# A change to a kernel

A Trainium2 kernel in raw Bass. Each change is traced through the code before it is run; then its result is given, and at the end why.

## The inputs

From the reference program:

~~~python
kernel_name = 'mk_prb_d1_jaxref_r8_bd8a87'
~~~

The reference program's inputs, by name, type and shape:

~~~text
L0_attn_x: float32 [8, 512, 128]
L0_attn_W1q: float32 [128, 128]
L0_attn_b1q: float32 [128]
L0_attn_W2q: float32 [128, 128]
L0_attn_b2q: float32 [128]
L0_attn_W1k: float32 [128, 128]
L0_attn_b1k: float32 [128]
L0_attn_W2k: float32 [128, 128]
L0_attn_b2k: float32 [128]
L0_attn_W1v: float32 [128, 128]
L0_attn_b1v: float32 [128]
L0_attn_W2v: float32 [128, 128]
L0_attn_b2v: float32 [128]
L0_attn_ln_w: float32 [128]
L0_attn_ln_b: float32 [128]
L0_ffn_Ws1: float32 [128, 512]
L0_ffn_bs1: float32 [512]
L0_ffn_Ws2: float32 [256, 128]
L0_ffn_bs2: float32 [128]
L0_ffn_We1: float32 [12, 128, 768]
L0_ffn_be1: float32 [12, 768]
L0_ffn_We2: float32 [12, 384, 128]
L0_ffn_be2: float32 [12, 128]
L0_ffn_Wr: float32 [128, 12]
L0_ffn_br: float32 [12]
~~~

## The kernel

This version passes the check below. Parts that the changes do not touch are left out, as marked.

~~~python
import concourse.bass as bass
from concourse import mybir
from contextlib import ExitStack
P = 128
BATCH, SEQ, D = 8, 512, 128
TOKENS = BATCH * SEQ
TPB = SEQ // P
TILES = TOKENS // P
E, TOP = 12, 2
HS, HR = 2 * D, 3 * D
CS, CR = HS // P, HR // P
SLOTS = 256
SUB = SLOTS // P
EXPERT_TILES = (TOP * TOKENS + E * (SLOTS - 1)) // SLOTS
ALL_SLOTS = EXPERT_TILES * SLOTS
SUBTILES = ALL_SLOTS // P
EPS = 1e-5
INV_SCALE = 1.0 / float(128 * 256) ** 0.5
INV_TAU = 1.0 / 1.5
MASKED = -3.0e38
ASSIGN = TOP * TILES
ET = E * TILES
PAIRS = BATCH // 2
E_PAIRS = EXPERT_TILES // 2
CHUNK = 16
INV_STEPS = ASSIGN // CHUNK
RING = 2
WEIGHT_RING = 4
E_TURNS = (EXPERT_TILES - 2) // WEIGHT_RING
C_ID = 0
C_MASK = C_ID + P
C_BEFORE = C_MASK + SEQ
C_REV = C_BEFORE + P
C_TILE = C_REV + ET
C_IOTA = C_TILE + EXPERT_TILES * E
C_TOKEN = C_IOTA + P
C_ALL = C_TOKEN + ASSIGN
B_1 = 0
B_2 = 3
B_S1 = 5
B_ALL = B_S1 + 2 * CS
R_BR = 0
R_B2V = R_BR + E
R_LNW = R_B2V + D
R_LNB = R_LNW + D
R_BS2 = R_LNB + D
R_ALL = R_BS2 + D
W1_ALL = 2 * HR + 2 * CR
W2_ALL = CR * D + D
def block_kernel(nc, x, w1, w2, ws1, ws2, expert1, expert2, wr, consts, bias_cols, bias_rows, out):
    fp32, fp32r, fp16 = mybir.dt.float32, mybir.dt.float32r, mybir.dt.float16
    i32, u32 = mybir.dt.int32, mybir.dt.uint32
    ALU, ACT, AX = mybir.AluOpType, mybir.ActivationFunctionType, mybir.AxisListType
    ds = bass.ds
    x_tiled = x.rearrange("b (t p) d -> p (b t) d", p=P)
    out_tiled = out.rearrange("b (t p) d -> p (b t) d", p=P)
    xn_rows = nc.dram_tensor("xn_rows", [TOKENS, D], fp32, kind="Internal").ap()
    slot_y = nc.dram_tensor("slot_y", [ALL_SLOTS, D], fp32, kind="Internal").ap()
# ... lines 59 to 63 left out
    with ctx:
        def sb(name, shape, dt=fp32):
            return ctx.enter_context(nc.sbuf_tensor(name, shape, dt))
        def sem(name):
            return ctx.enter_context(nc.semaphore(name))
        def sems(*names):
            return [sem(n) for n in names]
# ... lines 71 to 73 left out
        kT_all = sb("kT_all", [P, TOKENS])
        v_all = sb("v_all", [P, TILES, D])
        acc = sb("acc", [P, TILES, D])
        on_all = x_all
# ... lines 78 to 85 left out
        bcol = sb("bcol", [P, B_ALL])
# ... lines 87 to 95 left out
        half_neg = sb("half_neg", [P, TILES])
# ... lines 97 to 106 left out
        first = sb("first", [P, TILES])
# ... lines 108 to 112 left out
        slot = sb("slot", [P, TOP, TILES], u32)
# ... lines 114 to 117 left out
        weight = sb("weight", [P, TOP, TILES])
        h_sb = sb("h_sb", [P, 2, SEQ])
        kT_st = h_sb
        gate_sb = sb("gate_sb", [P, 2, SEQ])
# ... lines 122 to 136 left out
        e2_sb = [xnT_st[:, 0, :], xnT_st[:, 1, :], spare[:, 0:W2_ALL], spare[:, W2_ALL:2 * W2_ALL]]
        idx_st = sb("idx_st", [P, 2, SUB], u32)
        xs_sb = xn_st[:, :, 0:SUB, :]
        xsT_hi, xsT_lo = sb("xsT_hi", [P, 2, SLOTS], fp32r), sb("xsT_lo", [P, 2, SLOTS], fp32r)
        egate = gate_sb[:, :, 0:SLOTS]
        ys_sb = h_sb[:, 0, :].rearrange("p (u s d) -> p u s d", u=2, d=D)
        o_stats = sb("o_stats", [P, 2 * TPB, 6])
        o_mean, o_rstd, o_shift, o_var_eps, o_diff = (sb(n, [P, 2 * TPB]) for n in ("o_mean", "o_rstd", "o_shift", "o_var_eps", "o_diff"))
        y_st = scratch[:, 0:2 * TOP * SEQ].rearrange("p (u k t d) -> p u k t d", u=2, k=TOP, d=D)
        yidx_st = sb("yidx_st", [P, 2, TOP, TPB], u32)
        bank = [ctx.enter_context(nc.psum_tensor(f"bank{i}", [P, 512], fp32)) for i in range(8)]
        const_in, bias_in, w_in = sems("const_in", "bias_in", "w_in")
        x_in = [sem(f"x_in{q}") for q in range(4)]
        set_up, cast, w_high, w_low = sems("set_up", "cast", "w_high", "w_low")
        a_stat, a_step, a_var, a_rstd, a_shift = sems("a_stat", "a_step", "a_var", "a_rstd", "a_shift")
        a_xn, a_xn_act, a_tr, a_st, a_hi, a_lo, a_lg = sems("a_xn", "a_xn_act", "a_tr", "a_st", "a_hi", "a_lo", "a_lg")
        a_keep = sems("a_keep0", "a_keep1")
        b_h, b_gelu, b_o, b_evac = sems("b_h", "b_gelu", "b_o", "b_evac")
        r_step, r_taken, r_rank, r_slot, r_split, r_owner, r_gap, r_exp = sems(
            "r_step", "r_taken", "r_rank", "r_slot", "r_split", "r_owner", "r_gap", "r_exp")
        i_st, i_high, i_mm, i_done, i_map = sems("i_st", "i_high", "i_mm", "i_done", "i_map")
        e_x, e_st = (sems(f"{n}0", f"{n}1") for n in ("e_x", "e_st"))
        e_w1, e_w2 = ([sem(f"{n}{k}") for k in range(WEIGHT_RING)] for n in ("e_w1", "e_w2"))
        e_idx, e_tr, e_xhi, e_xlo, e_whi, e_wlo = sems("e_idx", "e_tr", "e_xhi", "e_xlo", "e_whi", "e_wlo")
        e_g, e_a, e_gate, e_act, e_y, e_yev = sems("e_g", "e_a", "e_gate", "e_act", "e_y", "e_yev")
        e_side, wait_holder = sems("e_side", "wait_holder")
        c_k, c_s, c_mask, c_o, c_stat, c_step, c_var, c_rstd, c_shift, c_on = sems(
            "c_k", "c_s", "c_mask", "c_o", "c_stat", "c_step", "c_var", "c_rstd", "c_shift", "c_on")
        d_g, d_a, d_gate, d_act, d_y, d_acc = sems("d_g", "d_a", "d_gate", "d_act", "d_y", "d_acc")
        gathered = sems("gathered0", "gathered1")
        f_idx, f_weight, f_w, f_res, f_scaled, f_y0, f_done, stored = sems(
            "f_idx", "f_weight", "f_w", "f_res", "f_scaled", "f_y0", "f_done", "stored")
        B_ITEMS, D_ITEMS = 3 * BATCH, CS * BATCH
        def expert_tile(i, n):
            return WEIGHT_RING * i + n, n % WEIGHT_RING, i + n // WEIGHT_RING, WEIGHT_RING // 2 * i + n // 2
        SIDE_PAIRS = TILES // 2
        QT = TILES // 4
        HALF = TILES // 2
        block = ctx.enter_context(nc.Block())
        @block.sync
        def _(sp):
# ... lines 178 to 183 left out
            sp.dma_start(brow[:, :], bias_rows).then_inc(bias_in, 16)
            sp.dma_start(bcol[:, :], bias_cols).then_inc(bias_in, 16)
            for n in range(3):
                sp.dma_start(w1_sb[:, n * D:(n + 1) * D], w1[n]).then_inc(w_in, 16)
# ... lines 188 to 190 left out
            with sp.Fori(0, PAIRS) as i:
                for u in range(2):
                    b = 2 * i + u
                    sp.wait_ge(a_xn, b + 1 + RING)
                    sp.sem_inc(wait_holder, 1)
                    sp.wait_ge(a_xn_act, b + 1)
                    sp.wait_ge(a_keep[u], 16 * i + 16)
                    sp.dma_start(xn_tiled[:, ds(b * TPB, TPB), :], xn_st[:, u, :, :]).then_inc(a_keep[u], 16)
            def owner_rows(j):
                return ds(sp.value_load(owner[0:1, ds(j, 1)], min_val=0, max_val=E - 1) * P, P)
            def load_first(t):
                j, k, _, _ = t
                rows = owner_rows(j)
                if not (isinstance(j, int) and j < WEIGHT_RING):
                    sp.wait_ge(e_wlo, CR * (j - 1))
                    sp.sem_inc(wait_holder, 1)
                sp.dma_start(e1_sb[k], expert1_rows[rows, :]).then_inc(e_w1[k], 16)
            def load_second(t):
                j, k, _, _ = t
                rows = owner_rows(j)
                if not (isinstance(j, int) and j < WEIGHT_RING):
                    sp.wait_ge(e_yev, j - 1)
                    sp.sem_inc(wait_holder, 1)
                sp.dma_start(e2_sb[k], expert2_rows[rows, :]).then_inc(e_w2[k], 16)
            def store(t):
                j, k, _, _ = t
                sp.wait_ge(e_yev, j + 1 + RING)
                sp.dma_start(slot_y_tiled[:, ds(j * SUB, SUB), :], ys_sb[:, k % 2, :, :]).then_inc(e_st[k % 2], 16)
            sp.wait_ge(r_owner, 1)
            for n in range(2):
                load_first(expert_tile(0, n))
            sp.wait_ge(a_lo, BATCH + RING)
            for n in range(2):
                load_second(expert_tile(0, n))
# ... lines 225 to 228 left out
            TURNS = (EXPERT_TILES - WEIGHT_RING) // WEIGHT_RING
            with sp.Fori(0, TURNS) as i:
                for n in range(WEIGHT_RING):
                    load_first(expert_tile(i, n + WEIGHT_RING))
                    store(expert_tile(i, n))
                    load_second(expert_tile(i, n + WEIGHT_RING))
            for n in range(WEIGHT_RING * TURNS, EXPERT_TILES):
                if n + WEIGHT_RING < EXPERT_TILES:
                    load_first(expert_tile(0, n + WEIGHT_RING))
                    load_second(expert_tile(0, n + WEIGHT_RING))
                store(expert_tile(0, n))
            with sp.Fori(0, BATCH) as b:
                sp.wait_ge(f_done, b + 1 + RING)
                sp.dma_start(out_tiled[:, ds(b * TPB, TPB), :], acc[:, ds(b * TPB, TPB), :]).then_inc(stored, 16)
            sp.wait_ge(stored, 16 * BATCH)
        @block.gpsimd
        def _(pool):
            pool.sem_inc(a_lo, RING)
            nc.gpsimd.memset(half_neg[:, :], -0.5).then_inc(set_up, 1)
            nc.gpsimd.memset(ones16[:, :], 1.0).then_inc(set_up, 1)
            nc.gpsimd.memset(zeros16[:, :], 0.0).then_inc(set_up, 1)
            nc.gpsimd.memset(ones_et[:, :], 1.0).then_inc(set_up, 1)
            pool.wait_ge(set_up, 4)
            for h in range(2):
                at = slice(h * HALF, (h + 1) * HALF)
                pool.wait_ge(a_var, h + 1)
                nc.gpsimd.tensor_tensor(x_rstd[:, at], var_eps[:, at], half_neg[:, at], ALU.pow).then_inc(a_rstd, 1)
            with pool.Fori(0, PAIRS) as i:
                for u in range(2):
                    b = 2 * i + u
                    pool.wait_ge(a_hi, b + 1 + RING)
                    nc.gpsimd.tensor_tensor(xT_lo[:, ds(b * SEQ, SEQ)], xnT_st[:, u, :],
                                            xT_hi[:, ds(b * SEQ, SEQ)].bitcast(fp32), ALU.subtract).then_inc(a_lo, 1)
            pool.wait_ge(w_high, 2)
            nc.gpsimd.tensor_tensor(w1_lo[:, :], w1_sb[:, :], w1_hi[:, :].bitcast(fp32), ALU.subtract).then_inc(w_low, 1)
            nc.gpsimd.tensor_tensor(ws1_lo[:, :], ws1_sb[:, :], ws1_hi[:, :].bitcast(fp32), ALU.subtract).then_inc(w_low, 1)
            def gather_rows(j, u):
                pool.wait_ge(e_tr, j + 1)
                nc.gpsimd.tensor_copy(idx_st[:, u, :], slot_token[:, ds(j * SUB, SUB)]).then_inc(e_idx, 1)
                pool.wait_ge(e_idx, j + 1)
                pool.sem_inc(wait_holder, 1)
                for s in range(SUB):
                    nc.gpsimd.indirect_dma_start(xs_sb[:, u, s, :], None, xn_rows,
                                                 bass.IndirectOffsetOnAxis(ap=idx_st[:, u, s:s + 1], axis=0)).then_inc(e_x[u], 16)
            def prepare(i):
                at = ds(2 * i, 2)
                nc.gpsimd.tensor_tensor(acc[:, at, :], x_all[:, at, :], lnb_bs2[:, :].unsqueeze(1).to_broadcast([P, 2, D]),
                                        ALU.add).then_inc(e_side, 1)
                nc.gpsimd.tensor_tensor(v_all[:, at, :], v_all[:, at, :],
                                        brow[:, R_B2V:R_B2V + D].unsqueeze(1).to_broadcast([P, 2, D]), ALU.add).then_inc(e_side, 1)
            pool.wait_ge(i_map, 1)
            for u in range(2):
                pool.wait_ge(a_keep[u], 16 * PAIRS + 16)
            pool.wait_ge(b_evac, B_ITEMS + RING)
            with pool.Fori(0, SIDE_PAIRS) as i:
                for u in range(2):
                    gather_rows(2 * i + u, u)
                prepare(i)
            with pool.Fori(SIDE_PAIRS, E_PAIRS) as i:
                for u in range(2):
                    gather_rows(2 * i + u, u)
            gather_rows(EXPERT_TILES - 1, 0)
            def gather_back(b, u):
                pool.wait_ge(f_done, b + 1)
                nc.gpsimd.tensor_copy(yidx_st[:, u, :, :], slot[:, :, ds(b * TPB, TPB)]).then_inc(f_idx, 1)
                pool.wait_ge(f_idx, b + 1)
                pool.sem_inc(wait_holder, 1)
                for k in range(TOP):
                    for t in range(TPB):
                        nc.gpsimd.indirect_dma_start(y_st[:, u, k, t, :], None, slot_y,
                                                     bass.IndirectOffsetOnAxis(ap=yidx_st[:, u, k, t:t + 1], axis=0)
                                                     ).then_inc(gathered[u], 16)
            pool.wait_ge(e_st[0], 16 * (EXPERT_TILES - E_PAIRS) + 16)
            pool.wait_ge(e_st[1], 16 * E_PAIRS + 16)
            with pool.Fori(0, PAIRS) as i:
                gather_back(2 * i, 0)
                pool.wait_ge(c_var, i + 1)
                nc.gpsimd.tensor_tensor(o_rstd[:, :], o_var_eps[:, :], half_neg[:, 0:2 * TPB], ALU.pow).then_inc(c_rstd, 1)
                gather_back(2 * i + 1, 1)
        @block.scalar
        def _(act):
            for s in (a_st, a_hi, b_gelu, b_evac, e_xhi, e_gate, c_on, d_gate):
                act.sem_inc(s, RING)
            for h in range(2):
                act.wait_ge(a_shift, h + 1)
                with act.Fori(h * PAIRS // 2, (h + 1) * PAIRS // 2) as i:
                    for u in range(2):
                        b = 2 * i + u
# ... lines 317 to 319 left out
                        nc.scalar.activation(xn_st[:, u, TPB - 1, :], x_all[:, ds(t, 1), :].rearrange("p a d -> p (a d)"), ACT.Identity,
                                             bias=x_shift[:, ds(t, 1)], scale=x_rstd[:, ds(t, 1)]).then_inc(a_xn_act, 1)
                    for u in range(2):
                        b = 2 * i + u
                        act.wait_ge(a_tr, b + 1 + RING)
                        act.wait_ge(a_lg, b + 1)
                        act.wait_ge(a_lo, b + 1)
                        nc.scalar.activation(xnT_st[:, u, :], bank[4 + u][:, :], ACT.Copy).then_inc(a_st, 1)
                        nc.scalar.activation(xT_hi[:, ds(b * SEQ, SEQ)], bank[4 + u][:, :], ACT.Copy).then_inc(a_hi, 1)
            act.wait_ge(w_in, 16 * 8)
            nc.scalar.activation(w1_hi[:, :], w1_sb[:, :], ACT.Copy).then_inc(w_high, 1)
            nc.scalar.activation(ws1_hi[:, :], ws1_sb[:, :], ACT.Copy).then_inc(w_high, 1)
            act.wait_ge(bias_in, 48)
            nc.scalar.mul(qbias[:, :], bcol[:, B_2:B_2 + 1], INV_SCALE).then_inc(w_high, 1)
            act.wait_ge(w_high, 3)
            def gelu(m, n, h):
                act.wait_ge(b_h, m + 1)
                act.wait_ge(b_o, m + 1)
                nc.scalar.activation(h_sb[:, h, :], bank[h][:, :], ACT.Gelu, bias=bcol[:, B_1 + n:B_1 + n + 1]).then_inc(b_gelu, 1)
            def evac(m, b, n, h):
                act.wait_ge(b_o, m + 1 + RING)
                if n == 0:
                    nc.scalar.activation(qT_all[:, ds(b * SEQ, SEQ)], bank[2 + h][:, :], ACT.Identity,
                                         bias=qbias[:, :], scale=INV_SCALE).then_inc(b_evac, 1)
                elif n == 1:
                    nc.scalar.activation(kT_all[:, ds(b * SEQ, SEQ)], bank[2 + h][:, :], ACT.Identity,
                                         bias=bcol[:, B_2 + 1:B_2 + 2]).then_inc(b_evac, 1)
                else:
                    nc.scalar.activation(v_all[:, ds(b * TPB, TPB), :],
                                         bank[2 + h][:, :].rearrange("p (t d) -> p t d", d=D), ACT.Copy).then_inc(b_evac, 1)
            def qkv_pair(i):
                for k in range(6):
                    gelu(6 * i + k, k % 3, k % 2)
                    if k:
                        evac(6 * i + k - 1, 2 * i + (k - 1) // 3, (k - 1) % 3, (k - 1) % 2)
                evac(6 * i + 5, 2 * i + 1, 2, 1)
# ... lines 356 to 361 left out
            def weight_high(t, c):
                j, k, use, _ = t
                if c == 0:
                    act.wait_ge(e_w1[k], 16 * use + 16)
                at = slice(c * 2 * P, (c + 1) * 2 * P)
                nc.scalar.activation(e1_hi[:, k % 2, at], e1_sb[k][:, at], ACT.Copy).then_inc(e_whi, 1)
            def rows_high(t):
                j, u = t[0], t[1] % 2
                act.wait_ge(e_tr, j + 1 + RING)
                nc.scalar.activation(xsT_hi[:, u, :], bank[2 + u][:, 0:SLOTS], ACT.Copy).then_inc(e_xhi, 1)
            def expert_gates(t, after):
                j, u = t[0], t[1] % 2
                for c in range(CR):
                    m = CR * j + c
                    g = (CR * u + c) % 2
                    act.wait_ge(e_g, m + 1)
                    act.wait_ge(e_act, m + 1)
                    nc.scalar.activation(egate[:, g, :], bank[4 + g][:, 0:SLOTS], ACT.Gelu,
                                         bias=eb1[:, u, CR + c:CR + c + 1]).then_inc(e_gate, 1)
                    if after:
                        if c == 1:
                            rows_high(after)
                        weight_high(after, c)
            for c in range(CR):
                weight_high(expert_tile(0, 0), c)
            rows_high(expert_tile(0, 0))
            expert_gates(expert_tile(0, 0), expert_tile(0, 1))
            with act.Fori(0, E_TURNS) as i:
                for n in range(1, 1 + WEIGHT_RING):
                    expert_gates(expert_tile(i, n), expert_tile(i, n + 1))
            for n in range(1 + WEIGHT_RING * E_TURNS, EXPERT_TILES):
                expert_gates(expert_tile(0, n), expert_tile(0, n + 1) if n + 1 < EXPERT_TILES else None)
            def y_scale(b, u):
                act.wait_ge(gathered[u], 16 * TOP * TPB * (b // 2 + 1) if isinstance(b, int) else 16 * TOP * TPB * (turn[0] + 1))
                for k in range(TOP):
                    for t in range(TPB):
                        last = nc.scalar.activation(y_st[:, u, k, t, :], y_st[:, u, k, t, :], ACT.Copy,
                                                    scale=weight[:, k, ds(b * TPB + t, 1)])
                last.then_inc(f_scaled, 1)
            turn = [None]
            act.wait_ge(f_weight, 1)
            act.wait_ge(e_st[0], 16 * (EXPERT_TILES - E_PAIRS) + 16)
            act.wait_ge(e_st[1], 16 * E_PAIRS + 16)
            act.wait_ge(e_side, 2 * SIDE_PAIRS)
            with act.Fori(0, PAIRS) as i:
                turn[0] = i
                for u in range(2):
                    b = 2 * i + u
                    act.wait_ge(c_o, b + 1)
                    nc.scalar.activation(kT_st[:, u, :], kT_all[:, ds(b * SEQ, SEQ)], ACT.Copy).then_inc(c_k, 1)
                for k in range(2 * CS):
                    m = 2 * CS * i + k
                    c = k % CS
                    act.wait_ge(d_g, m + 1)
                    act.wait_ge(d_act, m + 1)
                    nc.scalar.activation(gate_sb[:, k % 2, :], bank[4 + k % 2][:, :], ACT.Gelu,
                                         bias=bcol[:, B_S1 + CS + c:B_S1 + CS + c + 1]).then_inc(d_gate, 1)
                    if k == 0:
                        act.wait_ge(c_shift, i + 1)
                        for u in range(2):
                            for t in range(TPB):
                                s = u * TPB + t
                                last = nc.scalar.activation(on_all[:, ds((2 * i + u) * TPB + t, 1), :].rearrange("p a d -> p (a d)"),
                                                            bank[u][:, t * D:(t + 1) * D], ACT.Identity,
                                                            bias=o_shift[:, s:s + 1], scale=o_rstd[:, s:s + 1])
                            last.then_inc(c_on, 1)
                y_scale(2 * i, 0)
                y_scale(2 * i + 1, 1)
        @block.vector
        def _(dve):
            steps = [0]
            def step(ins):
                steps[0] += 1
                ins.then_inc(r_step, 1)
                dve.wait_ge(r_step, steps[0])
            def moments(stats, mean, var, dif, counter, base, made):
                even, odd = stats[:, :, 1], stats[:, :, 4]
                nc.vector.tensor_tensor(mean, even, odd, ALU.add).then_inc(counter, 1)
                nc.vector.tensor_tensor(dif, even, odd, ALU.subtract).then_inc(counter, 1)
                nc.vector.tensor_tensor(var, stats[:, :, 2], stats[:, :, 5], ALU.add).then_inc(counter, 1)
                dve.wait_ge(counter, base + 3)
                nc.vector.tensor_tensor(dif, dif, dif, ALU.mult).then_inc(counter, 1)
                nc.vector.tensor_scalar(var, var, 1.0 / D, EPS, ALU.mult, ALU.add).then_inc(counter, 1)
                nc.vector.tensor_scalar(mean, mean, 0.5, None, ALU.mult).then_inc(counter, 1)
                dve.wait_ge(counter, base + 6)
                nc.vector.scalar_tensor_tensor(var, dif, 0.25, var, ALU.mult, ALU.add).then_inc(made, 1)
            for s in (a_xn, e_act, e_xlo, e_yev, c_mask, d_act, d_acc, f_done):
                dve.sem_inc(s, RING)
            dve.sem_inc(e_wlo, RING * CR)
            for h in range(2):
                for q in (2 * h, 2 * h + 1):
                    dve.wait_ge(x_in[q], 16)
                    with dve.Fori(q * QT // 2, (q + 1) * QT // 2) as t:
                        for s in range(2):
                            last = nc.vector.bn_stats(x_stats[:, ds(2 * t + s, 1), :].rearrange("p a d -> p (a d)"),
                                                      x_all[:, ds(2 * t + s, 1), :].rearrange("p a d -> p (a d)"))
                        last.then_inc(a_stat, 1)
                dve.wait_ge(a_stat, (h + 1) * HALF // 2)
                at = slice(h * HALF, (h + 1) * HALF)
                moments(x_stats[:, at, :], x_mean[:, at], var_eps[:, at], diff[:, at], a_step, 6 * h, a_var)
            for h in range(2):
                at = slice(h * HALF, (h + 1) * HALF)
                dve.wait_ge(a_rstd, h + 1)
                nc.vector.scalar_tensor_tensor(x_shift[:, at], x_mean[:, at], -1.0, x_rstd[:, at], ALU.mult, ALU.mult).then_inc(a_shift, 1)
                with dve.Fori(h * PAIRS // 2, (h + 1) * PAIRS // 2) as i:
                    for u in range(2):
# ... lines 468 to 470 left out
                        for t in range(TPB - 1):
                            last = nc.vector.tensor_scalar(xn_st[:, u, t, :],
                                                           x_all[:, ds(b * TPB + t, 1), :].rearrange("p a d -> p (a d)"),
                                                           x_mean[:, ds(b * TPB + t, 1)], x_rstd[:, ds(b * TPB + t, 1)],
                                                           ALU.subtract, ALU.mult)
                        last.then_inc(a_xn, 1)
            dve.wait_ge(const_in, 16)
            dve.wait_ge(bias_in, 48)
            nc.vector.tensor_copy(before16[:, :], cst[:, C_BEFORE:C_BEFORE + P]).then_inc(cast, 1)
            nc.vector.tensor_copy(iota16[:, :], cst[:, C_IOTA:C_IOTA + P]).then_inc(cast, 1)
            nc.vector.tensor_tensor(lnb_bs2[:, :], brow[:, R_LNB:R_LNB + D], brow[:, R_BS2:R_BS2 + D], ALU.add).then_inc(cast, 1)
            def et(ap):
                return ap.rearrange("p (e t) -> p e t", t=TILES)
            def te(ap):
                return ap.rearrange("p (e t) -> p t e", t=TILES)
            def over_e(ap):
                return ap.unsqueeze(1).to_broadcast([P, E, TILES])
            def over_t(ap):
                return ap.unsqueeze(2).to_broadcast([P, E, TILES])
# ... lines 490 to 557 left out
            def weight_low(t, c):
                j, k, use, _ = t
                if c == 0:
                    dve.wait_ge(e_w1[k], 16 * use + 16)
                    nc.vector.tensor_copy(eb1[:, k % 2, :], e1_sb[k][:, 2 * HR:W1_ALL])
                dve.wait_ge(e_whi, CR * j + c + 1)
                at = slice(c * 2 * P, (c + 1) * 2 * P)
                nc.vector.tensor_tensor(e1_lo[:, k % 2, at], e1_sb[k][:, at], e1_hi[:, k % 2, at].bitcast(fp32),
                                        ALU.subtract).then_inc(e_wlo, 1)
            def rows_low(t):
                j, u = t[0], t[1] % 2
                dve.wait_ge(e_xhi, j + 1 + RING)
                nc.vector.tensor_tensor(xsT_lo[:, u, :], bank[2 + u][:, 0:SLOTS], xsT_hi[:, u, :].bitcast(fp32),
                                        ALU.subtract).then_inc(e_xlo, 1)
# ... lines 572 to 586 left out
            def expert_rows(t):
                j, k, _, pair = t
                u = k % 2
                dve.wait_ge(e_y, j + 1 + RING)
                dve.wait_ge(e_st[u], 16 * pair + 16)
                for s in range(SUB):
                    last = nc.vector.tensor_tensor(ys_sb[:, u, s, :], bank[u][:, s * D:(s + 1) * D], e2_sb[k][:, CR * D:W2_ALL], ALU.add)
                last.then_inc(e_yev, 1)
# ... lines 595 to 606 left out
            def scores_out(i, k):
                u, j = k // TPB, k % TPB
                w = SEQ - j * P
                dve.wait_ge(c_s, 2 * TPB * i + k + 1)
                nc.vector.tensor_tensor(sT[:, u, j, 0:w], bank[2 + k % 2][:, 0:w], mask[:, 0:w], ALU.mult).then_inc(c_mask, 1)
            def row_stats(b, u):
                dve.wait_ge(c_o, b + 1 + RING)
                for t in range(TPB):
                    last = nc.vector.bn_stats(o_stats[:, u * TPB + t, :], bank[u][:, t * D:(t + 1) * D])
                last.then_inc(c_stat, 1)
            def shared_act(i, k):
                m = 2 * CS * i + k
                c = k % CS
                dve.wait_ge(d_a, m + 1)
                dve.wait_ge(d_gate, m + 1 + RING)
                if c == 0:
                    dve.wait_ge(d_y, 2 * i + k // CS + 1)
                nc.vector.scalar_tensor_tensor(act_sb[:, k // CS, c, :], bank[6 + k % 2][:, :], bcol[:, B_S1 + c:B_S1 + c + 1],
                                               gate_sb[:, k % 2, :], ALU.add, ALU.mult).then_inc(d_act, 1)
            def add_attention(b):
                at = ds(b * TPB, TPB)
                dve.wait_ge(c_on, b + 1 + RING)
                nc.vector.tensor_tensor(on_all[:, at, :], on_all[:, at, :],
                                        brow[:, R_LNW:R_LNW + D].unsqueeze(1).to_broadcast([P, TPB, D]), ALU.mult).then_inc(f_w, 1)
                dve.wait_ge(f_w, b + 1)
                nc.vector.tensor_tensor(acc[:, at, :], acc[:, at, :], on_all[:, at, :], ALU.add).then_inc(f_res, 1)
            def add_shared(b, u):
                at = ds(b * TPB, TPB)
                dve.wait_ge(d_y, b + 1 + RING)
                dve.wait_ge(f_res, b + 1)
                nc.vector.tensor_tensor(acc[:, at, :], acc[:, at, :], bank[2 + u][:, :].rearrange("p (t d) -> p t d", d=D),
                                        ALU.add).then_inc(d_acc, 1)
            def add_experts(b, u):
                at = ds(b * TPB, TPB)
                dve.wait_ge(f_scaled, b + 1)
                dve.wait_ge(d_acc, b + 1 + RING)
                nc.vector.tensor_tensor(acc[:, at, :], acc[:, at, :], y_st[:, u, 0, :, :], ALU.add).then_inc(f_y0, 1)
                dve.wait_ge(f_y0, b + 1)
                nc.vector.tensor_tensor(acc[:, at, :], acc[:, at, :], y_st[:, u, 1, :, :], ALU.add).then_inc(f_done, 1)
            dve.wait_ge(e_side, 2 * SIDE_PAIRS)
            with dve.Fori(0, PAIRS) as i:
                for k in range(TPB + 2):
                    scores_out(i, k)
                row_stats(2 * i, 0)
                for k in range(TPB + 2, 2 * TPB):
                    scores_out(i, k)
                row_stats(2 * i + 1, 1)
                dve.wait_ge(c_stat, 2 * i + 2)
                moments(o_stats[:, :, :], o_mean[:, :], o_var_eps[:, :], o_diff[:, :], c_step, 6 * i, c_var)
                shared_act(i, 0)
                dve.wait_ge(c_rstd, i + 1)
                nc.vector.scalar_tensor_tensor(o_shift[:, :], o_mean[:, :], -1.0, o_rstd[:, :], ALU.mult, ALU.mult).then_inc(c_shift, 1)
                for k in range(1, CS + 1):
                    shared_act(i, k)
                add_attention(2 * i)
                add_attention(2 * i + 1)
                for k in range(CS + 1, 2 * CS):
                    shared_act(i, k)
                for u in range(2):
                    add_shared(2 * i + u, u)
                for u in range(2):
                    add_experts(2 * i + u, u)
        @block.tensor
        def _(pe):
            mm = nc.tensor.matmul
            for s in (a_tr, a_lg, b_o, i_mm, e_tr, e_y, c_o, d_y):
                pe.sem_inc(s, RING)
            def split_mm(dst, w_high, w_low, x_high, x_low):
                mm(dst, w_high, x_high, start=True, stop=False)
                mm(dst, w_high, x_low, start=False, stop=False)
                return mm(dst, w_low, x_high, start=False, stop=True)
            pe.wait_ge(const_in, 16)
            pe.wait_ge(bias_in, 48)
            with pe.Fori(0, PAIRS) as i:
                for u in range(2):
                    b = 2 * i + u
                    pe.wait_ge(a_xn, b + 1 + RING)
                    pe.wait_ge(a_xn_act, b + 1)
                    pe.wait_ge(a_hi, b + 1)
                    for t in range(TPB):
                        last = nc.tensor.transpose(bank[4 + u][:, t * P:(t + 1) * P], xn_st[:, u, t, :], ident)
                    last.then_inc(a_tr, 1)
                for u in range(2):
                    b = 2 * i + u
                    pe.wait_ge(a_st, b + 1 + RING)
                    for t in range(TPB):
                        last = mm(bank[6][:, ds((b * TPB + t) * E, E)], xnT_st[:, u, t * P:(t + 1) * P], wr_sb[:, :],
                                  start=True, stop=True)
                    last.then_inc(a_lg, 1)
            def hidden(m, b, n, h):
                pe.wait_ge(b_gelu, m + 1)
                split_mm(bank[h][:, :], w1_hi[:, n * D:(n + 1) * D], w1_lo[:, n * D:(n + 1) * D],
                         xT_hi[:, ds(b * SEQ, SEQ)], xT_lo[:, ds(b * SEQ, SEQ)]).then_inc(b_h, 1)
            def second(m, n, h):
                pe.wait_ge(b_gelu, m + 1 + RING)
                pe.wait_ge(b_evac, m + 1)
                if n < 2:
                    mm(bank[2 + h][:, :], w2_sb[:, n, :], h_sb[:, h, :], start=True, stop=True).then_inc(b_o, 1)
                else:
                    for t in range(TPB):
                        last = mm(bank[2 + h][:, t * D:(t + 1) * D], h_sb[:, h, t * P:(t + 1) * P], w2_sb[:, n, :],
                                  start=True, stop=True)
                    last.then_inc(b_o, 1)
            def qkv_pair(i):
                for k in range(6):
                    hidden(6 * i + k, 2 * i + k // 3, k % 3, k % 2)
                    if k:
                        second(6 * i + k - 1, (k - 1) % 3, (k - 1) % 2)
                second(6 * i + 5, 2, 1)
# ... lines 716 to 733 left out
            def slot_transposes(t):
                j, k, _, pair = t
                u = k % 2
                pe.wait_ge(e_x[u], 16 * SUB * pair + 16 * SUB)
                pe.wait_ge(e_xlo, j + 1)
                for s in range(SUB):
                    last = nc.tensor.transpose(bank[2 + u][:, s * P:(s + 1) * P], xs_sb[:, u, s, :], ident)
                last.then_inc(e_tr, 1)
# ... lines 742 to 754 left out
            def expert_down(t, c):
                j, k, use, _ = t
                u = k % 2
                if c == 0:
                    pe.wait_ge(e_w2[k], 16 * use + 16)
                    pe.wait_ge(e_yev, j + 1)
                pe.wait_ge(e_act, CR * j + c + 1 + RING)
                for s in range(SUB):
                    last = mm(bank[u][:, s * D:(s + 1) * D], eact[:, u, c, s * P:(s + 1) * P], e2_sb[k][:, c * D:(c + 1) * D],
                              start=(c == 0 and s == 0), stop=(c == CR - 1 and s == SUB - 1))
                if c == CR - 1:
                    last.then_inc(e_y, 1)
            def expert(t, before, after):
                for c in range(CR):
                    expert_up(t, c)
                    if c == 1 and after:
                        slot_transposes(after)
                    if before:
                        expert_down(before, c)
# ... lines 774 to 777 left out
            with pe.Fori(0, E_TURNS) as i:
                for n in range(1, 1 + WEIGHT_RING):
                    expert(expert_tile(i, n), expert_tile(i, n - 1), expert_tile(i, n + 1))
            for n in range(1 + WEIGHT_RING * E_TURNS, EXPERT_TILES):
                expert(expert_tile(0, n), expert_tile(0, n - 1), expert_tile(0, n + 1) if n + 1 < EXPERT_TILES else None)
            for c in range(CR):
                expert_down(expert_tile(0, EXPERT_TILES - 1), c)
            def scores(i, k):
                u, j = k // TPB, k % TPB
                b = 2 * i + u
                if j == 0:
                    pe.wait_ge(c_k, b + 1)
                pe.wait_ge(c_mask, 2 * TPB * i + k + 1)
                mm(bank[2 + k % 2][:, 0:SEQ - j * P], kT_st[:, u, j * P:(j + 1) * P],
                   qT_all[:, ds(b * SEQ + j * P, SEQ - j * P)], start=True, stop=True).then_inc(c_s, 1)
            def attend(i, u):
                b = 2 * i + u
                pe.wait_ge(c_mask, 2 * TPB * i + TPB * (u + 1) + RING)
                pe.wait_ge(c_on, b + 1)
                for t in range(TPB):
                    for j in range(t + 1):
                        last = mm(bank[u][:, t * D:(t + 1) * D], sT[:, u, j, (t - j) * P:(t - j + 1) * P],
                                  v_all[:, ds(b * TPB + j, 1), :].rearrange("p a d -> p (a d)"), start=(j == 0), stop=(j == t))
                last.then_inc(c_o, 1)
            def shared_up(i, k):
                m = 2 * CS * i + k
                c = k % CS
                at = ds((2 * i + k // CS) * SEQ, SEQ)
                pe.wait_ge(d_gate, m + 1)
                cols = slice(HS + c * P, HS + (c + 1) * P)
                split_mm(bank[4 + k % 2][:, :], ws1_hi[:, cols], ws1_lo[:, cols], xT_hi[:, at], xT_lo[:, at]).then_inc(d_g, 1)
                pe.wait_ge(d_act, m + 1)
                cols = slice(c * P, (c + 1) * P)
                split_mm(bank[6 + k % 2][:, :], ws1_hi[:, cols], ws1_lo[:, cols], xT_hi[:, at], xT_lo[:, at]).then_inc(d_a, 1)
            def shared_down(i, u):
                pe.wait_ge(d_act, 2 * CS * i + CS * (u + 1) + RING)
                pe.wait_ge(c_mask, 2 * TPB * (i + 1) + RING)
                for t in range(TPB):
                    for c in range(CS):
                        last = mm(bank[2 + u][:, t * D:(t + 1) * D], act_sb[:, u, c, t * P:(t + 1) * P], ws2_sb[:, c, :],
                                  start=(c == 0), stop=(c == CS - 1))
                last.then_inc(d_y, 1)
            pe.wait_ge(e_yev, EXPERT_TILES + RING)
            pe.wait_ge(e_side, 2 * SIDE_PAIRS)
            with pe.Fori(0, PAIRS) as i:
                pe.wait_ge(d_acc, 2 * i + RING)
                for k in range(TPB + 2):
                    scores(i, k)
                attend(i, 0)
                for k in range(TPB + 2, 2 * TPB):
                    scores(i, k)
                attend(i, 1)
                for k in range(CS + 1):
                    shared_up(i, k)
                shared_down(i, 0)
# ... lines 833 to 835 left out
def kernel(**inputs):
# ... lines 837 to 839 left out
    def a(name):
        return np.ascontiguousarray(inputs["L0_" + name])
# ... lines 842 to 850 left out
    c[:, C_TOKEN:C_ALL] = np.tile(np.arange(TILES), TOP)[None, :] * P + row - TOKENS // 2
# ... lines 852 to 865 left out
    args = [nc.dram_tensor(f"in_{n}", v.shape, mybir.dt.from_np(v.dtype), kind="ExternalInput").ap() for n, v in arrays.items()]
    out = nc.dram_tensor("out_0", (BATCH, SEQ, D), mybir.dt.float32, kind="ExternalOutput").ap()
# ... lines 868 to 871 left out
~~~

## The check

Each version is built for the chip and then run in the instruction-level simulator with its race detector on. The run must end, and the outputs must be finite and agree with the reference within bounds. A version can fail by a data race, a semaphore race, a deadlock, NaN or inf, wrong values, a read of memory that it has not written, or a refusal by the build. The simulator fills memory that was never written with NaN and refuses most reads of bytes that still belong to an earlier tile.

## Change 1, to the kernel above

~~~diff
--- before.py
+++ after.py
@@ -143,7 +143,6 @@
         o_stats = sb("o_stats", [P, 2 * TPB, 6])
         o_mean, o_rstd, o_shift, o_var_eps, o_diff = (sb(n, [P, 2 * TPB]) for n in ("o_mean", "o_rstd", "o_shift", "o_var_eps", "o_diff"))
         y_st = scratch[:, 0:2 * TOP * SEQ].rearrange("p (u k t d) -> p u k t d", u=2, k=TOP, d=D)
-        yidx_st = sb("yidx_st", [P, 2, TOP, TPB], u32)
         bank = [ctx.enter_context(nc.psum_tensor(f"bank{i}", [P, 512], fp32)) for i in range(8)]
         const_in, bias_in, w_in = sems("const_in", "bias_in", "w_in")
         x_in = [sem(f"x_in{q}") for q in range(4)]
@@ -164,8 +163,8 @@
             "c_k", "c_s", "c_mask", "c_o", "c_stat", "c_step", "c_var", "c_rstd", "c_shift", "c_on")
         d_g, d_a, d_gate, d_act, d_y, d_acc = sems("d_g", "d_a", "d_gate", "d_act", "d_y", "d_acc")
         gathered = sems("gathered0", "gathered1")
-        f_idx, f_weight, f_w, f_res, f_scaled, f_y0, f_done, stored = sems(
-            "f_idx", "f_weight", "f_w", "f_res", "f_scaled", "f_y0", "f_done", "stored")
+        f_weight, f_scaled, f_w, f_y0, f_y1, f_res, stored = sems(
+            "f_weight", "f_scaled", "f_w", "f_y0", "f_y1", "f_res", "stored")
         B_ITEMS, D_ITEMS = 3 * BATCH, CS * BATCH
         def expert_tile(i, n):
             return WEIGHT_RING * i + n, n % WEIGHT_RING, i + n // WEIGHT_RING, WEIGHT_RING // 2 * i + n // 2
@@ -238,7 +237,7 @@
                     load_second(expert_tile(0, n + WEIGHT_RING))
                 store(expert_tile(0, n))
             with sp.Fori(0, BATCH) as b:
-                sp.wait_ge(f_done, b + 1 + RING)
+                sp.wait_ge(f_res, b + 1)
                 sp.dma_start(out_tiled[:, ds(b * TPB, TPB), :], acc[:, ds(b * TPB, TPB), :]).then_inc(stored, 16)
             sp.wait_ge(stored, 16 * BATCH)
         @block.gpsimd
@@ -288,23 +287,19 @@
                 for u in range(2):
                     gather_rows(2 * i + u, u)
             gather_rows(EXPERT_TILES - 1, 0)
-            def gather_back(b, u):
-                pool.wait_ge(f_done, b + 1)
-                nc.gpsimd.tensor_copy(yidx_st[:, u, :, :], slot[:, :, ds(b * TPB, TPB)]).then_inc(f_idx, 1)
-                pool.wait_ge(f_idx, b + 1)
-                pool.sem_inc(wait_holder, 1)
+            pool.wait_ge(e_st[0], 16 * (EXPERT_TILES - E_PAIRS) + 16)
+            pool.wait_ge(e_st[1], 16 * E_PAIRS + 16)
+            for b in range(BATCH):
+                if b >= 2:
+                    pool.wait_ge(f_y1, b - 1)
                 for k in range(TOP):
                     for t in range(TPB):
-                        nc.gpsimd.indirect_dma_start(y_st[:, u, k, t, :], None, slot_y,
-                                                     bass.IndirectOffsetOnAxis(ap=yidx_st[:, u, k, t:t + 1], axis=0)
-                                                     ).then_inc(gathered[u], 16)
-            pool.wait_ge(e_st[0], 16 * (EXPERT_TILES - E_PAIRS) + 16)
-            pool.wait_ge(e_st[1], 16 * E_PAIRS + 16)
-            with pool.Fori(0, PAIRS) as i:
-                gather_back(2 * i, 0)
-                pool.wait_ge(c_var, i + 1)
-                nc.gpsimd.tensor_tensor(o_rstd[:, :], o_var_eps[:, :], half_neg[:, 0:2 * TPB], ALU.pow).then_inc(c_rstd, 1)
-                gather_back(2 * i + 1, 1)
+                        nc.gpsimd.indirect_dma_start(y_st[:, b % 2, k, t, :], None, slot_y,
+                                                     bass.IndirectOffsetOnAxis(ap=slot[:, k, b * TPB + t:b * TPB + t + 1], axis=0)
+                                                     ).then_inc(gathered[b % 2], 16)
+                        if b % 2 == 1 and (k, t) == (0, 1):
+                            pool.wait_ge(c_var, b // 2 + 1)
+                            nc.gpsimd.tensor_tensor(o_rstd[:, :], o_var_eps[:, :], half_neg[:, 0:2 * TPB], ALU.pow).then_inc(c_rstd, 1)
         @block.scalar
         def _(act):
             for s in (a_st, a_hi, b_gelu, b_evac, e_xhi, e_gate, c_on, d_gate):
@@ -391,42 +386,57 @@
                     expert_gates(expert_tile(i, n), expert_tile(i, n + 1))
             for n in range(1 + WEIGHT_RING * E_TURNS, EXPERT_TILES):
                 expert_gates(expert_tile(0, n), expert_tile(0, n + 1) if n + 1 < EXPERT_TILES else None)
-            def y_scale(b, u):
-                act.wait_ge(gathered[u], 16 * TOP * TPB * (b // 2 + 1) if isinstance(b, int) else 16 * TOP * TPB * (turn[0] + 1))
-                for k in range(TOP):
-                    for t in range(TPB):
-                        last = nc.scalar.activation(y_st[:, u, k, t, :], y_st[:, u, k, t, :], ACT.Copy,
-                                                    scale=weight[:, k, ds(b * TPB + t, 1)])
+            def scale_rows(b, u, turn, k):
+                act.wait_ge(gathered[u], 16 * TOP * TPB * turn + 16 * TPB * (k + 1))
+                for t in range(TPB):
+                    last = nc.scalar.activation(y_st[:, u, k, t, :], y_st[:, u, k, t, :], ACT.Copy,
+                                                scale=weight[:, k, ds(b * TPB + t, 1)])
                 last.then_inc(f_scaled, 1)
-            turn = [None]
+            def keys(b, u):
+                act.wait_ge(c_o, b + 1)
+                nc.scalar.activation(kT_st[:, u, :], kT_all[:, ds(b * SEQ, SEQ)], ACT.Copy).then_inc(c_k, 1)
+            def shared_gate(i, k):
+                m = 2 * CS * i + k
+                c = k % CS
+                act.wait_ge(d_g, m + 1)
+                act.wait_ge(d_act, m + 1)
+                nc.scalar.activation(gate_sb[:, k % 2, :], bank[4 + k % 2][:, :], ACT.Gelu,
+                                     bias=bcol[:, B_S1 + CS + c:B_S1 + CS + c + 1]).then_inc(d_gate, 1)
+            def attention_rows(i, u):
+                act.wait_ge(c_shift, i + 1)
+                for t in range(TPB):
+                    s = u * TPB + t
+                    last = nc.scalar.activation(on_all[:, ds((2 * i + u) * TPB + t, 1), :].rearrange("p a d -> p (a d)"),
+                                                bank[u][:, t * D:(t + 1) * D], ACT.Identity,
+                                                bias=o_shift[:, s:s + 1], scale=o_rstd[:, s:s + 1])
+                last.then_inc(c_on, 1)
+            def tail_turn(i, first, last):
+                if not first:
+                    for k in range(TOP):
+                        scale_rows(2 * i - 1, 1, i - 1, k)
+                shared_gate(i, 0)
+                if not last:
+                    keys(2 * i + 2, 0)
+                    keys(2 * i + 3, 1)
+                shared_gate(i, 1)
+                scale_rows(2 * i, 0, i, 0)
+                shared_gate(i, 2)
+                scale_rows(2 * i, 0, i, 1)
+                shared_gate(i, 3)
+                attention_rows(i, 0)
+                attention_rows(i, 1)
             act.wait_ge(f_weight, 1)
             act.wait_ge(e_st[0], 16 * (EXPERT_TILES - E_PAIRS) + 16)
             act.wait_ge(e_st[1], 16 * E_PAIRS + 16)
             act.wait_ge(e_side, 2 * SIDE_PAIRS)
-            with act.Fori(0, PAIRS) as i:
-                turn[0] = i
-                for u in range(2):
-                    b = 2 * i + u
-                    act.wait_ge(c_o, b + 1)
-                    nc.scalar.activation(kT_st[:, u, :], kT_all[:, ds(b * SEQ, SEQ)], ACT.Copy).then_inc(c_k, 1)
-                for k in range(2 * CS):
-                    m = 2 * CS * i + k
-                    c = k % CS
-                    act.wait_ge(d_g, m + 1)
-                    act.wait_ge(d_act, m + 1)
-                    nc.scalar.activation(gate_sb[:, k % 2, :], bank[4 + k % 2][:, :], ACT.Gelu,
-                                         bias=bcol[:, B_S1 + CS + c:B_S1 + CS + c + 1]).then_inc(d_gate, 1)
-                    if k == 0:
-                        act.wait_ge(c_shift, i + 1)
-                        for u in range(2):
-                            for t in range(TPB):
-                                s = u * TPB + t
-                                last = nc.scalar.activation(on_all[:, ds((2 * i + u) * TPB + t, 1), :].rearrange("p a d -> p (a d)"),
-                                                            bank[u][:, t * D:(t + 1) * D], ACT.Identity,
-                                                            bias=o_shift[:, s:s + 1], scale=o_rstd[:, s:s + 1])
-                            last.then_inc(c_on, 1)
-                y_scale(2 * i, 0)
-                y_scale(2 * i + 1, 1)
+            keys(0, 0)
+            keys(1, 1)
+            tail_turn(0, True, False)
+            with act.Fori(1, PAIRS - 1) as i:
+                tail_turn(i, False, False)
+            tail_turn(PAIRS - 1, False, True)
+            for k in range(TOP):
+                scale_rows(BATCH - 1, 1, PAIRS - 1, k)
         @block.vector
         def _(dve):
             steps = [0]
@@ -445,7 +455,7 @@
                 nc.vector.tensor_scalar(mean, mean, 0.5, None, ALU.mult).then_inc(counter, 1)
                 dve.wait_ge(counter, base + 6)
                 nc.vector.scalar_tensor_tensor(var, dif, 0.25, var, ALU.mult, ALU.add).then_inc(made, 1)
-            for s in (a_xn, e_act, e_xlo, e_yev, c_mask, d_act, d_acc, f_done):
+            for s in (a_xn, e_act, e_xlo, e_yev, c_mask, d_act, d_acc):
                 dve.sem_inc(s, RING)
             dve.sem_inc(e_wlo, RING * CR)
             for h in range(2):
@@ -629,43 +639,56 @@
                 nc.vector.tensor_tensor(on_all[:, at, :], on_all[:, at, :],
                                         brow[:, R_LNW:R_LNW + D].unsqueeze(1).to_broadcast([P, TPB, D]), ALU.mult).then_inc(f_w, 1)
                 dve.wait_ge(f_w, b + 1)
+                dve.wait_ge(f_y1, b + 1)
+                dve.wait_ge(d_acc, b + 1 + RING)
                 nc.vector.tensor_tensor(acc[:, at, :], acc[:, at, :], on_all[:, at, :], ALU.add).then_inc(f_res, 1)
             def add_shared(b, u):
                 at = ds(b * TPB, TPB)
                 dve.wait_ge(d_y, b + 1 + RING)
-                dve.wait_ge(f_res, b + 1)
+                if u == 0:
+                    dve.wait_ge(f_y1, b + 1)
                 nc.vector.tensor_tensor(acc[:, at, :], acc[:, at, :], bank[2 + u][:, :].rearrange("p (t d) -> p t d", d=D),
                                         ALU.add).then_inc(d_acc, 1)
             def add_experts(b, u):
                 at = ds(b * TPB, TPB)
-                dve.wait_ge(f_scaled, b + 1)
-                dve.wait_ge(d_acc, b + 1 + RING)
-                nc.vector.tensor_tensor(acc[:, at, :], acc[:, at, :], y_st[:, u, 0, :, :], ALU.add).then_inc(f_y0, 1)
-                dve.wait_ge(f_y0, b + 1)
-                nc.vector.tensor_tensor(acc[:, at, :], acc[:, at, :], y_st[:, u, 1, :, :], ALU.add).then_inc(f_done, 1)
-            dve.wait_ge(e_side, 2 * SIDE_PAIRS)
-            with dve.Fori(0, PAIRS) as i:
+                if u == 1:
+                    dve.wait_ge(d_acc, b + 1 + RING)
+                for k, done in enumerate((f_y0, f_y1)):
+                    dve.wait_ge(f_scaled, TOP * b + k + 1)
+                    if k == 1:
+                        dve.wait_ge(f_y0, b + 1)
+                    nc.vector.tensor_tensor(acc[:, at, :], acc[:, at, :], y_st[:, u, k, :, :], ALU.add).then_inc(done, 1)
+            def tail_turn(i, first):
                 for k in range(TPB + 2):
                     scores_out(i, k)
+                if not first:
+                    add_attention(2 * i - 2)
                 row_stats(2 * i, 0)
                 for k in range(TPB + 2, 2 * TPB):
                     scores_out(i, k)
+                if not first:
+                    add_experts(2 * i - 1, 1)
                 row_stats(2 * i + 1, 1)
                 dve.wait_ge(c_stat, 2 * i + 2)
                 moments(o_stats[:, :, :], o_mean[:, :], o_var_eps[:, :], o_diff[:, :], c_step, 6 * i, c_var)
                 shared_act(i, 0)
                 dve.wait_ge(c_rstd, i + 1)
                 nc.vector.scalar_tensor_tensor(o_shift[:, :], o_mean[:, :], -1.0, o_rstd[:, :], ALU.mult, ALU.mult).then_inc(c_shift, 1)
-                for k in range(1, CS + 1):
-                    shared_act(i, k)
-                add_attention(2 * i)
-                add_attention(2 * i + 1)
-                for k in range(CS + 1, 2 * CS):
-                    shared_act(i, k)
-                for u in range(2):
-                    add_shared(2 * i + u, u)
-                for u in range(2):
-                    add_experts(2 * i + u, u)
+                shared_act(i, 1)
+                if not first:
+                    add_attention(2 * i - 1)
+                shared_act(i, 2)
+                add_experts(2 * i, 0)
+                add_shared(2 * i, 0)
+                shared_act(i, 3)
+                add_shared(2 * i + 1, 1)
+            dve.wait_ge(e_side, 2 * SIDE_PAIRS)
+            tail_turn(0, True)
+            with dve.Fori(1, PAIRS) as i:
+                tail_turn(i, False)
+            add_attention(BATCH - 2)
+            add_experts(BATCH - 1, 1)
+            add_attention(BATCH - 1)
         @block.tensor
         def _(pe):
             mm = nc.tensor.matmul
@@ -784,9 +807,11 @@
                 expert_down(expert_tile(0, EXPERT_TILES - 1), c)
             def scores(i, k):
                 u, j = k // TPB, k % TPB
-                b = 2 * i + u
+                b, b0 = 2 * i + u, 2 * i
                 if j == 0:
                     pe.wait_ge(c_k, b + 1)
+                if k < 2:
+                    pe.wait_ge(d_acc, b0 + k + 1)
                 pe.wait_ge(c_mask, 2 * TPB * i + k + 1)
                 mm(bank[2 + k % 2][:, 0:SEQ - j * P], kT_st[:, u, j * P:(j + 1) * P],
                    qT_all[:, ds(b * SEQ + j * P, SEQ - j * P)], start=True, stop=True).then_inc(c_s, 1)
@@ -820,7 +845,6 @@
             pe.wait_ge(e_yev, EXPERT_TILES + RING)
             pe.wait_ge(e_side, 2 * SIDE_PAIRS)
             with pe.Fori(0, PAIRS) as i:
-                pe.wait_ge(d_acc, 2 * i + RING)
                 for k in range(TPB + 2):
                     scores(i, k)
                 attend(i, 0)
~~~

### Trace

1. The diff, hunk by hunk.
 - `yidx_st` is deleted.
 - `f_idx` and `f_done` go; `f_y1` comes.
 - SP's final loop waits on `f_res` instead of `f_done`.
 - Pool drops `gather_back`. An unrolled loop over 8 batches gathers into `y_st[:, b % 2]` with offsets read straight from `slot`, and `o_rstd` is made after the second gather of each odd batch.
 - ACT is split into `scale_rows`, `keys`, `shared_gate`, `attention_rows` and `tail_turn`, skewed across turns. `f_scaled` now counts two per batch.
 - DVE no longer seeds `f_done`. Its tail is reordered, with `add_attention` last for every batch.
 - PE's per-turn `d_acc` wait moves into `scores` for k < 2 (banks 2 and 3).

2. Does PE write bank 2 or 3 too early? `d_acc` starts at RING = 2. `pe.wait_ge(d_acc, b0 + k + 1)` asks 1 and 2 in turn 0, both met. In turn 1, k=0 asks 3, so add_shared(0) has read bank 2; k=1 asks 4, so add_shared(1) has read bank 3. In turn 3 the values are 7 and 8, after batches 4 and 5. Later k are held by `c_mask`. Each wait names exactly the reader of its own bank.

3. Key staging: `keys(2i+2, 0)` now runs in turn i and overwrites `kT_st[:, 0]`. `act.wait_ge(c_o, b + 1)` asks 3 for b=2; with the seed of 2 that is attend(0,0), issued behind scores 0..5. Keys for b=3 ask 4, which is attend(0,1), behind scores 6 and 7. MATMULs complete in program order according to the Trainium skill's TensorE page, so the readers of each half are done. The first two calls ask 1 and 2 and are met by the seed, after ACT's `e_st` waits have freed `h_sb` from its `ys_sb` use.

4. The accumulation in `acc`. Even batch 0: experts (`f_y0` 1, `f_y1` 1), shared (`f_y1` >= 1), then attention in turn 1 (`f_y1` >= 1, `d_acc` >= 3). Odd batch 1: shared in turn 0, then experts in turn 1 with `d_acc` >= 4, then attention with `f_y1` >= 2. The expert order is 0, 1, 2, ..., 7, so the counts stay in sequence. After the loop come attention 6, experts 7 and attention 7. `f_res` therefore marks the last add of each batch, and SP's `f_res >= b + 1` is enough for the store.

5. Reuse of `o_shift` and `o_rstd`: turn 1 may overwrite them only after attention_rows(0,·) has read them. attend(1,1) waits `c_on` >= 4, meaning both row sets are out; row_stats(3) waits for that attend; `c_var` and the new `o_shift` follow. Ordered.

6. Is there a cycle? Pool b=2 asks `f_y1` >= 1, made in DVE turn 0 from batch 0's gathers. Pool b=3 asks `f_y1` >= 2, made by `add_experts(1, 1)` in DVE turn 1 before its moments; Pool then waits `c_var` >= 2, which follows on DVE. ACT's scale of batch 1 opens turn 1 and needs only gathers issued earlier. ACT's gates need `d_g`, and `d_act` two items back. In DVE turn i, shared_act 2 waits for gate 2, behind scale k=0 of batch 2i, whose gathers need `f_y1` >= 2i-1 from turn i-1. The printed lines give no cycle. PE's shared_up 3 and shared_down(i,1) are in lines left out.

7. New operands: `slot[:, k, b * TPB + t:b * TPB + t + 1]` is a [P, 1] u32 column with a static offset, the same form as the old `yidx_st[:, u, k, t:t + 1]`. Pool already read `slot` at this stage; its writer is in lines left out. Reuse of `y_st[:, b % 2]` is held by `pool.wait_ge(f_y1, b - 1)`: 1 for b=2, so both halves of batch 0 have been read by DVE.

8. Now the gather count. Each batch issues TOP * TPB = 8 indirect DMAs, all with `.then_inc(gathered[b % 2], 16)`, 128 in all. The old wait was `16 * TOP * TPB * (turn + 1)`: 128, 256 and so on, the whole of what could be in flight. The new one is `act.wait_ge(gathered[u], 16 * TOP * TPB * turn + 16 * TPB * (k + 1))`. For b=0 it is 64 at k=0 and 128 at k=1; for b=2 it is 192 and 256.

9. Does 64 mean the first four gathers have landed? Pool issues the four k=1 gathers straight after the four k=0 gathers, for b=0 with no wait between. The Trainium skill's DMA page says that the increment of 16 is made up of one +1 from each of 16 engines that finish independently, and that with two DMAs in flight on one semaphore a wait on the earlier share can pass on the later one's early completions. So 64 can be reached with, say, 60 from k=0 and 4 from k=1.

10. Could something else separate them? For odd b the `c_var` wait lies after (0, 1), but it waits for none of this batch's gathers, leaving four k=0 gathers and four k=1 gathers unseparated. For b >= 2 the `f_y1` wait precedes the whole batch only. ACT waits for nothing else tied to the k=0 gathers. The same Pool queue gives no order of completion: the page says that nothing orders DMAs across the engines. The suspicion stands in all eight batches.

11. Consequence: `scale_rows(.., 0)` reads and rewrites `y_st[:, u, 0, t, :]` in place, possibly before its rows have landed. The k=1 wait at the full 128 is sound, as no later gather on that semaphore can be issued before `f_y1`.

12. Weighing: bank, key, `acc`, `o_rstd` and cycle checks close on printed lines. What remains is the partial wait on `gathered`, where increments of different unordered DMAs can meet one threshold. It is first met at batch 0, wait 64. The data race on `y_st` is its consequence, and wrong values would need an unlucky schedule; the wait itself is ambiguous on every schedule. The forecast is a semaphore race on `gathered0`.

Verdict before the run: it fails with a semaphore race (chance of passing: 9 in 100).

### Result

The version failed with a semaphore race.

~~~text
SemaphoreRace: Activation (I-1484) waits for semaphore $184 gathered0 >= 64, which can be met by Pool (I-785) (incremented it to 16), Pool (I-788) (incremented it to 32), Pool (I-791) (incremented it to 48), Pool (I-794) (incremented it to 64) and also by Pool (I-797) (incremented it to 80), Pool (I-800) (incremented it to 96), Pool (I-803) (incremented it to 112), Pool (I-806) (incremented it to 128): on hardware the wait may pass after either.
~~~

## Trying a fix

Steps 9 and 10 found this fault. Activation's `gathered0 >= 64` is the k=0 wait of batch 0; Pool (I-785) to (I-794) are its k=0 gathers and (I-797) to (I-806) its k=1 gathers. Each k needs its own semaphore, for both values of u.

~~~diff
--- before.py
+++ after.py
@@ -163,5 +163,5 @@
             "c_k", "c_s", "c_mask", "c_o", "c_stat", "c_step", "c_var", "c_rstd", "c_shift", "c_on")
         d_g, d_a, d_gate, d_act, d_y, d_acc = sems("d_g", "d_a", "d_gate", "d_act", "d_y", "d_acc")
-        gathered = sems("gathered0", "gathered1")
+        gathered = [sems(f"gathered{u}_0", f"gathered{u}_1") for u in range(2)]
         f_weight, f_scaled, f_w, f_y0, f_y1, f_res, stored = sems(
             "f_weight", "f_scaled", "f_w", "f_y0", "f_y1", "f_res", "stored")
@@ -297,5 +297,5 @@
                         nc.gpsimd.indirect_dma_start(y_st[:, b % 2, k, t, :], None, slot_y,
                                                      bass.IndirectOffsetOnAxis(ap=slot[:, k, b * TPB + t:b * TPB + t + 1], axis=0)
-                                                     ).then_inc(gathered[b % 2], 16)
+                                                     ).then_inc(gathered[b % 2][k], 16)
                         if b % 2 == 1 and (k, t) == (0, 1):
                             pool.wait_ge(c_var, b // 2 + 1)
@@ -388,5 +388,5 @@
                 expert_gates(expert_tile(0, n), expert_tile(0, n + 1) if n + 1 < EXPERT_TILES else None)
             def scale_rows(b, u, turn, k):
-                act.wait_ge(gathered[u], 16 * TOP * TPB * turn + 16 * TPB * (k + 1))
+                act.wait_ge(gathered[u][k], 16 * TPB * turn + 16 * TPB)
                 for t in range(TPB):
                     last = nc.scalar.activation(y_st[:, u, k, t, :], y_st[:, u, k, t, :], ACT.Copy,
~~~

Each semaphore now receives 64 per batch, and each wait asks for everything issued on it so far. Batch b+2 cannot add to it before `f_y1 >= b + 1`, which lies behind both scalings of batch b, so no later gather can fill the count. Two more semaphores are used; the message's index 184 suggests room below 256. The risk left is a second fault hidden in the reordered tails or unprinted lines, though the printed counts close. Chance of passing: 87 in 100.

The patched version passed the check.

The run confirms that no second fault shows in the simulator once each half counts on its own; it was not run on a chip. The patch cures the fault: 64 per turn is now all that has been issued on the semaphore named in the wait. It puts no order between the gathers and keeps the early scaling of the k = 0 rows while the k = 1 gathers may be in flight. It costs two more semaphores. The printed lines show no other place to mend.

## Why change 1 failed

The deciding rule is in the Trainium skill's DMA page: each of up to 16 engines posts its own +1, and DMAs are not ordered among themselves, so a count short of everything in flight does not say which DMA has landed. Before the change, `y_scale` waited for all 128 of a turn, and the `f_done` wait held back the next gathers into that half.

A chip could be harmed too: the page reports stale reads on trn2 from two in-flight DMAs sharing a semaphore. Here ACT could scale rows of `y_st` before the gather lands and leave them unscaled (not run).

The trace in hindsight. The forecast was right. Steps 8 to 10 decided it, and they hold. The `d_acc`, `c_o` and `f_y1` counts also recompute.

The result settles the doubt over the partial wait. It does not show the stale read of step 11. Step 6 left shared_up 3 and shared_down(i,1) to left-out lines, and step 7 the writer of `slot`; the patched version, which keeps these lines, passed the check in the simulator.

To carry over. When a wait for all DMAs on a semaphore is split into waits for part of them, check each DMA on that semaphore that the wait does not count. It is safe if it is ordered after the wait or after the completion of the DMAs that the wait counts; if it is ordered after neither, the count does not say which have landed.
